# A change to a kernel

A Trainium2 kernel in raw Bass for eight cores. Each change is traced through the code before it is run; then its result is given, and at the end why.

## The inputs

From the reference program:

~~~python
kernel_name = 'mk_seq_preln_d1_jaxref_1024_af4056'
def setup_inputs(seed: int = 0):
    np.random.seed(seed)
    _w = jnp.asarray
    def _L0_attn_setup():
        import jax, jax.numpy as jnp
        import numpy as np
        import math
        HIDDEN = 1024
        HEADS = 16
        HEAD = HIDDEN // HEADS
        B, N = (2, 2048)
        NEG_INF = -10000.0
        key = jax.random.key(seed)
        k1, k2, k3, k4, k5 = jax.random.split(key, 5)
        s = 1.0 / math.sqrt(HIDDEN)
        return {'encodings': jax.random.normal(k1, (B, N, HIDDEN), dtype=jnp.float32), 'attn_w': jax.random.uniform(k2, (3 * HIDDEN, HIDDEN), minval=-s, maxval=s, dtype=jnp.float32), 'attn_b': jax.random.uniform(k3, (3 * HIDDEN,), minval=-s, maxval=s, dtype=jnp.float32), 'out_w': jax.random.uniform(k4, (HIDDEN, HIDDEN), minval=-s, maxval=s, dtype=jnp.float32), 'out_b': jax.random.uniform(k5, (HIDDEN,), minval=-s, maxval=s, dtype=jnp.float32)}
    _L0_attn_in = _L0_attn_setup()
    def _L0_ffn_setup():
        import jax, jax.numpy as jnp
        import numpy as np
        D_MODEL = 1024
        M = 64
        INNER = 16
        key = jax.random.key(seed)
        ks = jax.random.split(key, 9)
        def init(k, shape, fan_in):
            bound = 1.0 / np.sqrt(fan_in)
            return jax.random.uniform(k, shape, jnp.float32, -bound, bound)
        x = jax.random.normal(ks[0], (16, 4096, D_MODEL), dtype=jnp.float32)
        Win = init(ks[1], (D_MODEL, M), D_MODEL)
        bin_ = init(ks[2], (M,), D_MODEL)
        W1 = init(ks[3], (M, INNER), 1)
        b1 = init(ks[4], (M, INNER), 1)
        W2 = init(ks[5], (M, INNER), INNER)
        b2 = init(ks[6], (M,), INNER)
        Wout = init(ks[7], (M, D_MODEL), M)
        bout = init(ks[8], (D_MODEL,), M)
        return {'x': x, 'Win': Win, 'bin_': bin_, 'W1': W1, 'b1': b1, 'W2': W2, 'b2': b2, 'Wout': Wout, 'bout': bout}
    _L0_ffn_in = _L0_ffn_setup()
    _d = {
        "L0_attn_encodings": _L0_attn_in["encodings"],
        "L0_attn_attn_w": _L0_attn_in["attn_w"],
        "L0_attn_attn_b": _L0_attn_in["attn_b"],
        "L0_attn_out_w": _L0_attn_in["out_w"],
        "L0_attn_out_b": _L0_attn_in["out_b"],
        "L0_ffn_Win": _L0_ffn_in["Win"],
        "L0_ffn_bin_": _L0_ffn_in["bin_"],
        "L0_ffn_W1": _L0_ffn_in["W1"],
        "L0_ffn_b1": _L0_ffn_in["b1"],
        "L0_ffn_W2": _L0_ffn_in["W2"],
        "L0_ffn_b2": _L0_ffn_in["b2"],
        "L0_ffn_Wout": _L0_ffn_in["Wout"],
        "L0_ffn_bout": _L0_ffn_in["bout"],
    }
    _x0 = _d["L0_attn_encodings"]
    _d["L0_attn_encodings"] = jax.random.normal(jax.random.fold_in(jax.random.key(seed), 1), (32, 2048, 1024), dtype=_x0.dtype)
    del _x0
    return _d
~~~

## The kernel

This version passes the check below. Parts that the changes do not touch are left out, as marked.

~~~python
import numpy as np
import ml_dtypes
import concourse.bass as bass
import concourse.mybir as mybir
from concourse.bass_utils import run_bass_kernel_spmd
from contextlib import ExitStack
from collections import namedtuple
F32 = mybir.dt.float32
BF16 = mybir.dt.bfloat16
AF = mybir.ActivationFunctionType
ALU = mybir.AluOpType
NSEQ = 4
T = 2048
D = 1024
NH = 16
NP = 8
NG = 4
QB = 512
Step = namedtuple("Step", "kind i a b half")
PSF_KINDS = ("QK", "V", "T1", "T2", "CT", "OP", "SC", "FC", "WO", "BR")
def rounds_of(i):
    nkt = 4 * (i % NG + 1)
    return [(i, u, k0, k0 == 0, k0 + 2 == nkt) for u in range(NP) for k0 in range(0, nkt, 2)]
def tokens(i, nst):
    epi, nx = i - 1, i + 1
    has_n, has_e = nx < nst, 0 <= epi < nst
    C, H = [], []
    def chain(kind, st, a=0, b=0, need=0, side=()):
        C.append((kind, st, a, b, need, list(side)))
    def short(kind, st, a, b, need, side=()):
        H.append((kind, st, a, b, need, list(side)))
    def ls1(t):
        return [("LS", nx, 0, t)] if has_n else []
    def xb(t):
        return [("XB", epi, t, 0)] if has_e else []
    if i == 0:
# ... lines 37 to 44 left out
        lead = len(C)
        C[lead - 8][5].extend(ls1(0) + ls1(1) + [("LR", nx, 0, 0)])
        C[lead - 7][5].extend([("LN", nx, 0, 0)])
        for r in range(2):
            chain("BR", 0, r, 0)
    elif i < nst:
        extra = [ls1(0), ls1(1) + ([("LR", nx, 0, 0)] if has_n else []),
                 xb(0) + ([("LN", nx, 0, 0)] if has_n else []), xb(1)]
        for t in range(4):
            chain("V", i, t, 1, side=extra[t])
        chain("QK", i, 7, 0, side=xb(2))
        chain("QK", i, 7, 1, side=xb(3))
        lead = len(C)
    else:
        lead = 0
    op0 = len(C)
    if has_e:
        for t in range(4):
            for r in range(2):
                chain("OP", epi, t, r)
            C[-1][5].append(("LS", epi, 1, t))
        C[op0 + 3][5].append(("LR", epi, 1, 0))
        C[op0 + 4][5].append(("LN", epi, 1, 0))
        C[op0 + 7][5].append(("LR", epi, 1, 1))
    if has_n:
        for t in range(4):
            for h in range(2):
                side = []
                if h == 1:
                    if t < 2:
                        side.append(("LX", nx, t + 2, 0))
                    elif nx + 1 < nst:
                        side.append(("LX", nx + 1, t - 2, 0))
                    if t == 0:
                        side += [("LN", nx, 0, 1), ("LS", nx, 0, 2)]
                    elif t == 1:
                        side += [("LS", nx, 0, 3), ("LR", nx, 0, 1), ("LN", nx, 0, 2)]
                    elif t == 2:
                        side += [("LN", nx, 0, 3)]
                short("T1", nx, t, h, lead + (2 * t if has_e else 0), side)
    nt1 = len(H)
    if has_n:
        for u in range(3):
            for k in range(2):
                chain("QK", nx, u, k, need=nt1)
    if has_e:
        for t in range(4):
            for h in range(2):
                side = [("LN", epi, 1, t + 1)] if h == 1 and t < 3 else []
                short("T2", epi, t, h, op0 + (6, 7, 9, 10)[t] if has_n else op0 + 8, side)
        chain("SC", epi, need=len(H), side=[("RE", epi, j, 0) for j in range(0 if has_n else 8)])
    v0 = len(C)
    if has_n:
        for t in range(4):
            chain("V", nx, t, 0, need=nt1,
                  side=[("RE", epi, 2 * t + j, 0) for j in range(2)] if has_e else [])
    if has_e:
        chain("FC", epi)
        for t in range(4):
            for r in range(2):
                short("WO", epi, t, r, len(C) + (t if has_n else 0))
    if has_n:
        for u in range(3, 7):
            for k in range(2):
                chain("QK", nx, u, k, need=nt1)
    return C, H
SHORT_NS = {"T1": 240, "T2": 240, "CT": 240, "WO": 216}
CHAIN_NS = 1730
def plan(nst):
    out = []
    def add(kind, i, a=0, b=0, half=-1):
        out.append(Step(kind, i, a, b, half))
    def put(tok, which=None):
        kind, st, a, b, _, side = tok
        if which is None:
            add(kind, st, a, b, 2)
        else:
            add(kind, st, a, b, which)
        if which in (None, 1):
            for k in side:
                add(*k)
    for t in range(4):
        add("LX", 0, t)
    for t in range(4):
# ... lines 129 to 131 left out
        if t == 1:
            add("LN", 0, 0, 0)
    for t in range(4):
        for h in range(2):
            add("T1", 0, t, h, 2)
        if t < 3:
            add("LN", 0, 0, t + 1)
        if t < 2:
            add("LX", 1, t)
    for k in range(2):
        add("QK", 0, 0, k, 2)
    for t in range(4):
        add("V", 0, t, 0, 2)
# ... lines 145 to 147 left out
    for i in range(nst + 1):
        C, H = tokens(i, nst)
        total = len(C) * CHAIN_NS
        rs = rounds_of(i) if i < nst else []
        if i >= 1:
            for t in range(4):
                add("LXR", i - 1, t)
            for t in range(4 if i == nst else 0):
                add("XB", i - 1, t)
        nc_, nh, halfway, spent = 0, 0, False, 0.0
        wts = [1.0 + (0.5 if r[3] else 0.0) for r in rs]
        acc = 0.0
        pend = None
        def take_short():
            nonlocal nh
            if nh < len(H) and H[nh][4] <= nc_:
                put(H[nh])
                nh += 1
                return True
            return False
        def take_half():
            nonlocal nc_, halfway, spent
            if nc_ >= len(C) or C[nc_][4] > nh:
                return False
            put(C[nc_], 1 if halfway else 0)
            spent += CHAIN_NS / 2
            if halfway:
                nc_ += 1
            halfway = not halfway
            return True
        for m, (_, u, k0, first, last) in enumerate(rs):
# ... lines 179 to 182 left out
            if first and (i > 0 or u > 0):
                add("CT", *((i, u - 1) if u else (i - 1, 7)), 0, 2)
            else:
                take_short()
            if first and spent < acc * total - CHAIN_NS / 4:
                take_half()
            add("A", i, n)
            while spent < acc * total - CHAIN_NS / 4:
                if not take_half() and not take_short():
                    break
            n += 1
        if i == nst:
            add("CT", i - 1, 7, 0, 2)
        while nc_ < len(C) or nh < len(H):
            if not take_short():
                assert take_half(), (i, nc_, nh)
        assert not halfway
    return out
class Waiter:
    def __init__(self, engine):
        self.engine = engine
        self.seen = {}
    def wait_ge(self, sem, value):
        if value > self.seen.get(sem.num, 0):
            self.engine.wait_ge(sem, value)
            self.seen[sem.num] = value
def build_program(nseq=NSEQ):
    nc = bass.Bass(target_bir_lowering=False, dynamic_dma_scratch_size=8192)
    def din(name, shape, dt=F32):
        return nc.dram_tensor(name, shape, dt, kind="ExternalInput").ap()
    x_h = din("x", [nseq, T, D])
    out_h = nc.dram_tensor("out", [nseq, T, D], F32, kind="ExternalOutput").ap()
# ... lines 215 to 227 left out
    ident_h = din("ident", [128, 128], BF16)
    tril_h = din("tril", [128, 128], BF16)
    nst = nseq * NG
    steps = plan(nst)
    rounds = [r for i in range(nst) for r in rounds_of(i)]
    with ExitStack() as st:
        def sb(name, shape, dt):
            return st.enter_context(nc.sbuf_tensor(name, shape, dt))
# ... lines 236 to 242 left out
        s_v = sb("s_v", [128, 16 * NH * 65], BF16)
        s_q = sb("s_q", [128, NP * QB], BF16)
        s_xlnT = sb("s_xlnT", [128, 8 * QB], BF16)
        s_ct = [sb(f"s_ct{i}", [128, 8 * QB], BF16) for i in range(2)]
# ... lines 247 to 249 left out
        s_xln = [sb(f"s_xln{i}", [128, 1024], BF16) for i in range(2)]
        s_combn = sb("s_combn", [128, 512], BF16)
# ... lines 252 to 254 left out
        s_id = sb("s_id", [128, 128], BF16)
# ... lines 256 to 263 left out
        s_mv = [sb(f"s_mv{i}", [128, 8], F32) for i in range(2)]
        s_rs = [sb(f"s_rs{i}", [128, 4], F32) for i in range(2)]
        s_rc = sb("s_rc", [128, 8], F32)
        psS = st.enter_context(nc.psum_tensor("psS", [128, 2048], F32))
        psO = st.enter_context(nc.psum_tensor("psO", [128, 1024], F32))
        psF = [st.enter_context(nc.psum_tensor(f"psF{i}", [128, 512], F32)) for i in range(2)]
# ... lines 270 to 283 left out
        def masked_kts(i, k0):
            return [kt for kt in (k0, k0 + 1) if kt >= 4 * (i % NG)]
# ... lines 286 to 289 left out
        def on_act(s):
            return s.kind in ("QK", "V") and s.i % NG in (1, 2) and s.i > 0
        def sem(name):
            return st.enter_context(nc.semaphore(name))
        full = [sem(f"psF{f}_full") for f in range(2)]
        free = [sem(f"psF{f}_free") for f in range(2)]
        scored, expd, masked = sem("scored"), sem("expd"), sem("masked")
        attended, recipd, normed = sem("attended"), sem("recipd"), sem("normed")
# ... lines 298 to 301 left out
        xlnd = [sem(f"xln{k}") for k in range(2)]
        relud, biased = sem("relud"), sem("biased")
        consts, init = sem("consts_in"), sem("init_done")
# ... lines 305 to 312 left out
        def tok0(i):
            return divmod(i, NG)[0], divmod(i, NG)[1] * QB
        def half_cols(buf, h, t):
            return buf[:, 4 * h * QB:4 * (h + 1) * QB].rearrange("p (c t) -> p c t", c=4)[
                :, :, t * 128:(t + 1) * 128]
        def psum_ready(w, key):
            w.wait_ge(full[bank[key]], nth[key] + 1)
        def out_of_psum(w, key):
            w.wait_ge(free[bank[key]], nth[key] + 1)
        def x_source(i, t):
            return (s_xr[t], ld_xr[t], 16) if i == 0 and t >= 2 else (
                s_xl[t % 2], ld_xl[t % 2], 16 * (1 if i == 0 else 2 * i + t // 2))
        def sync(e):
            w = Waiter(e)
            for s in steps:
                i, t = s.i, s.a
                if s.kind == "LX":
                    dst, arrived, _ = x_source(i, t)
                    if i == 1 and t < 2:
                        w.wait_ge(xlnd[0], 2 * t + 2)
                    elif i >= 1:
                        w.wait_ge(xlnd[0], 8 * i + 2 * t - 2 if t >= 2 else 8 * i - 8 + 2 * t + 6)
                    sq, o = tok0(i)
                    e.dma_start(dst[:, :], x_h[sq, o + t * 128:o + (t + 1) * 128, :]).then_inc(arrived, 16)
                elif s.kind == "LXR":
                    if i == 0:
# ... lines 339 to 341 left out
                        else:
                            w.wait_ge(xlnd[0], 2 * t + 2)
# ... lines 344 to 347 left out
                elif s.kind == "WO" and s.b == 1:
# ... lines 349 to 352 left out
            for t in range(4):
                w.wait_ge(stored[t], 16 * nst)
        def tensor(e):
            w = Waiter(e)
            def chain(s, f, lhs, rhs, rows=128):
                for c in range(0 if s.half != 1 else 4, 8 if s.half != 0 else 4):
                    mm = e.matmul(psF[f][0:rows, :], lhs(c), rhs(c), start=c == 0, stop=c == 7,
                                  skip_group_check=True)
                    if c == 7:
                        mm.then_inc(full[f], 1)
            def transposes(f, buf, h):
                pf = psF[f][:, :].bitcast(BF16)
                for c in range(4):
                    cc = 4 * h + c
                    mm = e.transpose(pf[:, c * 128:(c + 1) * 128], buf[:, cc * 128:(cc + 1) * 128], s_id[:, :])
                mm.then_inc(full[f], 1)
            w.wait_ge(consts, 16 * 7)
            for s in steps:
# ... lines 371 to 393 left out
                elif s.kind == "A":
# ... lines 395 to 404 left out
                    for j in range(2):
# ... lines 406 to 412 left out
                        P = s_probs[(a % 2) * 2 + j]
                        for hi in range(2):
                            hh = 2 * u + hi
                            for t in range(m, 4):
                                mm = e.matmul(psO[:, hi * 512 + t * 65:hi * 512 + (t + 1) * 65],
# ... lines 418 to 420 left out
                                              stop=last and j == 1 and t == 3, skip_group_check=True)
                    mm.then_inc(attended, 1)
                elif s.kind == "QK":
                    if i == 0 and s.half != 1:
                        w.wait_ge(ld_wqk[a], 16)
                    for t in range(4):
                        for h in range(2):
                            out_of_psum(w, ("T1", i, t, h))
# ... lines 429 to 431 left out
                elif s.kind == "V":
                    if i == 0 and s.half != 1:
                        w.wait_ge(ld_wv[b], 16)
                    for h in range(2):
                        out_of_psum(w, ("T1", i, a, h))
                    chain(s, f, lambda c: s_xlnT[:, c * QB + a * 128:c * QB + (a + 1) * 128],
                          lambda c: s_wv[:, b * 4096 + c * 512:b * 4096 + (c + 1) * 512])
                elif s.kind == "T1" or s.kind == "T2":
                    k = 0 if s.kind == "T1" else 1
                    w.wait_ge(xlnd[k], 8 * i + 2 * a + b + 1)
                    transposes(f, s_xln[k], b)
                elif s.kind == "CT":
                    w.wait_ge(normed, 2 * (i * NP + a + 1))
                    transposes(f, s_combn, 0)
                elif s.kind == "OP":
                    for u in range(NP):
                        out_of_psum(w, ("CT", i, u, 0))
# ... lines 449 to 451 left out
                elif s.kind == "SC":
                    for t in range(4):
                        for h in range(2):
                            out_of_psum(w, ("T2", i, t, h))
# ... lines 456 to 479 left out
        def evacuate(e, w, s):
            i, a, b = s.i, s.a, s.b
            key = s[:4]
            f = bank[key]
            act = on_act(s)
            if s.kind == "QK":
                dst = (s_k[:, a * T + (i % NG) * QB:a * T + (i % NG + 1) * QB] if b
                       else s_q[:, a * QB:(a + 1) * QB])
                bias = s_bqk[:, a + 8 * b:a + 8 * b + 1]
                w.wait_ge(consts, 16 * 7)
                psum_ready(w, key)
                if act:
                    e.activation(dst, psF[f][:, :], AF.Identity, bias=bias).then_inc(free[f], 1)
                else:
                    e.tensor_scalar(dst, psF[f][:, :], bias, None, ALU.add).then_inc(free[f], 1)
                return
            if s.kind == "V":
                tt = (i % NG) * 4 + a
                dst = s_v[:, (tt * NH + 8 * b) * 65:(tt * NH + 8 * b + 8) * 65].rearrange(
                    "p (h l) -> p h l", l=65)[:, :, 0:64]
                src = psF[f][:, :].rearrange("p (h l) -> p h l", l=64)
            else:
                src = psF[f][:, :].bitcast(BF16)[:, 0:512]
                if s.kind == "CT":
                    dst = s_ct[i % 2][:, a * QB:(a + 1) * QB]
                else:
                    dst = half_cols(s_xlnT if s.kind == "T1" else s_ct[i % 2], b, a)
                    src = src.rearrange("p (c t) -> p c t", c=4)
            psum_ready(w, key)
            if act:
                e.copy(dst, src).then_inc(free[f], 1)
            else:
                e.tensor_copy(dst, src).then_inc(free[f], 1)
        def vector(e):
            w = Waiter(e)
# ... lines 515 to 519 left out
            for s in steps:
                i, a, b = s.i, s.a, s.b
                key = s[:4]
                if s.kind == "A":
# ... lines 524 to 528 left out
                    for hi in range(2):
                        ov = psO[:, hi * 512:hi * 512 + 260].rearrange("p (t l) -> p t l", l=65)
                        e.reciprocal(s_rc[:, hi * 4:hi * 4 + 4].unsqueeze(2), ov[:, :, 64:65]).then_inc(recipd, 1)
                    if unit:
                        psum_ready(w, ("CT", *divmod(unit - 1, NP), 0))
                    for hi in range(2):
                        ov = psO[:, hi * 512:hi * 512 + 260].rearrange("p (t l) -> p t l", l=65)
                        rc = s_rc[:, hi * 4:hi * 4 + 4].unsqueeze(2)
                        dst = s_combn[:, :].rearrange("p (t h l) -> p t h l", t=4, h=2)[:, :, hi, :]
                        w.wait_ge(recipd, 2 * unit + hi + 1)
                        e.tensor_tensor(dst, ov[:, :, 0:64], rc.broadcast_to([128, 4, 64]),
                                        ALU.mult).then_inc(normed, 1)
                elif s.kind == "LS":
                    if a:
# ... lines 543 to 546 left out
                    for h in range(2):
                        if a:
                            out_of_psum(w, ("OP", i, b, h))
                        e.bn_stats(s_st[a][:, b * 12 + h * 6:b * 12 + h * 6 + 6],
                                   src[:, h * 512:(h + 1) * 512]).then_inc(stat[a], 1)
                        nstat[a] += 1
                    w.wait_ge(stat[a], nstat[a])
                    e.bn_aggr(s_mv[a][:, b * 2:b * 2 + 2], s_st[a][:, b * 12:b * 12 + 12]).then_inc(mean[a], 1)
                elif s.kind == "LN":
                    src = s_xr[b] if a else x_source(i, b)[0]
                    w.wait_ge(rstd[a], 2 * i + b // 2 + 1)
                    for h in range(2):
                        if b:
                            psum_ready(w, ("T2" if a else "T1", i, b - 1, h))
                        elif i:
                            psum_ready(w, ("T2" if a else "T1", i - 1, 3, h))
                        e.tensor_scalar(s_xln[a][:, h * 512:(h + 1) * 512], src[:, h * 512:(h + 1) * 512],
                                        s_mv[a][:, b * 2:b * 2 + 1], s_rs[a][:, b:b + 1],
                                        ALU.subtract, ALU.mult).then_inc(xlnd[a], 1)
                elif s.half == 0:
                    continue
                elif s.kind in ("QK", "V", "T1", "T2", "CT"):
                    if not on_act(s):
                        evacuate(e, w, s)
                elif s.kind == "OP" or s.kind == "WO":
                    xr = s_xr[a][:, b * 512:(b + 1) * 512]
                    w.wait_ge(biased, 8 * i + 2 * a + b + 1)
                    psum_ready(w, key)
                    e.tensor_tensor(xr, psF[bank[key]][:, :], xr, ALU.add).then_inc(free[bank[key]], 1)
                elif s.kind == "SC":
                    if i:
                        w.wait_ge(relud, 8 * i)
                    w.wait_ge(consts, 16 * 7)
                    psum_ready(w, key)
                    e.tensor_scalar(s_s[:, :], psF[bank[key]][:, :], s_bin[:, 0:1], None,
                                    ALU.add).then_inc(free[bank[key]], 1)
                elif s.kind == "FC":
                    if i:
# ... lines 585 to 587 left out
                    e.tensor_scalar(s_g[0:64, :], psF[bank[key]][0:64, :], s_b2[:, 0:1], None,
                                    ALU.add).then_inc(free[bank[key]], 1)
                elif s.kind == "BR":
                    psum_ready(w, key)
                    e.tensor_copy(s_ob[:, a * 512:(a + 1) * 512],
                                  psF[bank[key]][:, :]).then_inc(free[bank[key]], 1)
        def scalar(e):
            w = Waiter(e)
            e.dma_start(s_id[:, :], ident_h).then_inc(consts, 16)
            for dst, src in ((s_tril, tril_h), (s_bqk, bqk_h), (s_w1, w1_h), (s_b1, b1_h), (s_bin, bin_h),
                             (s_b2, b2_h)):
                e.dma_start(dst[:, :], src).then_inc(consts, 16)
            for s in steps:
                i, a, b = s.i, s.a, s.b
                if s.kind == "S":
                    _, u, k0, _, _ = rounds[a]
                    for j in range(2):
                        c0 = max(0, k0 + j - 4 * (i % NG)) * 128
                        pv = s_probs[(a % 2) * 2 + j][:, :].rearrange("p (h c) -> p h c", h=2)
                        sv = psS[:, j * 1024:(j + 1) * 1024].rearrange("p (h c) -> p h c", h=2)
                        if a >= 2:
                            w.wait_ge(attended, a - 1)
                        w.wait_ge(scored, 2 * a + j + 1)
                        e.activation(pv[:, :, c0:512], sv[:, :, c0:512], AF.Exp, bias=0.0,
                                     scale=0.125).then_inc(expd, 1)
                elif s.kind == "LR":
                    w.wait_ge(init, 1)
                    w.wait_ge(mean[a], 4 * i + 2 * b + 2)
                    var = s_mv[a][:, b * 4:b * 4 + 4].rearrange("p (j k) -> p j k", k=2)[:, :, 1:2]
                    rs = s_rs[a][:, 2 * b:2 * b + 2]
                    e.activation(rs.unsqueeze(2), var, AF.Ln, bias=s_eps[:, 0:1]).then_inc(lnd[a], 1)
                    w.wait_ge(lnd[a], 2 * i + b + 1)
                    e.activation(rs, rs, AF.Exp, scale=-0.5).then_inc(rstd[a], 1)
                elif s.kind == "RE":
                    out_of_psum(w, ("SC", i, 0, 0))
                    w.wait_ge(consts, 16 * 7)
                    e.activation(s_ct[i % 2][:, a * QB:(a + 1) * QB], s_s[:, :], AF.Relu,
                                 bias=s_b1[:, a:a + 1], scale=s_w1[:, a:a + 1]).then_inc(relud, 1)
                elif s.kind in ("QK", "V", "T1", "T2", "CT") and s.half != 0 and on_act(s):
                    evacuate(e, w, s)
        def gpsimd(e):
            w = Waiter(e)
            def wqk(u):
                e.dma_start(s_wqk[:, u * 2048:(u + 1) * 2048], wqk_h[u]).then_inc(ld_wqk[u], 16)
            def wv(r):
                e.dma_start(s_wv[:, r * 4096:(r + 1) * 4096], wv_h[r]).then_inc(ld_wv[r], 16)
            wqk(0)
            wv(0)
            for u in range(1, 4):
                wqk(u)
            wv(1)
            for u in range(4, 8):
                wqk(u)
            for r in range(2):
                e.dma_start(s_ow[:, r * 4096:(r + 1) * 4096], ow_h[r]).then_inc(ld_ow[r], 16)
            e.dma_start(s_win[:, :].rearrange("p (c f) -> p c f", c=8),
                        win_h.rearrange("(c p) f -> p c f", c=8)).then_inc(ld_ffn, 16)
            e.dma_start(s_fmat[:, :].rearrange("p (c f) -> p c f", c=8),
                        fmat_h.rearrange("(c p) f -> p c f", c=8)).then_inc(ld_ffn, 16)
            e.dma_start(s_wout[:, :], wout_h).then_inc(ld_ffn, 16)
            e.dma_start(bvb[:, 0:8], bv_h).then_inc(ld_row, 16)
            e.dma_start(obr[0:1, 0:1024], ob_h).then_inc(ld_row, 16)
            w.wait_ge(consts, 16 * 7)
            for s in steps:
                i, a, b = s.i, s.a, s.b
                if s.kind == "S":
                    _, u, k0, _, _ = rounds[a]
                    g = i % NG
                    for j in range(2):
                        m = k0 + j - 4 * g
                        if m < 0:
                            continue
                        pv = s_probs[(a % 2) * 2 + j][:, :].rearrange("p (h c) -> p h c", h=2)
                        dg = pv[:, :, m * 128:(m + 1) * 128]
                        tri = s_tril[:, :].unsqueeze(1).broadcast_to([128, 2, 128])
                        w.wait_ge(expd, 2 * a + j + 1)
                        e.tensor_tensor(dg, dg, tri, ALU.mult).then_inc(masked, 1)
                elif s.kind == "XB":
                    for r in range(2):
                        out_of_psum(w, ("BR", 0, r, 0))
                    w.wait_ge(ld_xr[a], 16 * (i + 1 + (a >= 2)))
                    for h in range(2):
                        c = slice(h * 512, (h + 1) * 512)
                        e.tensor_tensor(s_xr[a][:, c], s_xr[a][:, c], s_ob[:, c], ALU.add).then_inc(biased, 1)
# ... lines 672 to 677 left out
def prep_inputs(inputs):
# ... lines 679 to 697 left out
        np.stack([wq, wk], axis=3).transpose(2, 1, 0, 3, 4).reshape(NP, 128, 2048))
    def by_half(w):
        return np.ascontiguousarray(
            w.reshape(8, 128, 2, 512).transpose(2, 1, 0, 3).reshape(2, 128, 4096))
    bqk = np.ascontiguousarray(
        np.concatenate([ab[q_rows].reshape(8, 128), ab[k_rows].reshape(8, 128)], axis=0).T)
    def halves(w):
        return np.ascontiguousarray(
            np.concatenate([w[:, 0::2], w[:, 1::2]], axis=0).astype(np.float32))
# ... lines 707 to 712 left out
    return {
# ... lines 714 to 723 left out
        "ident": np.eye(128, dtype=ml_dtypes.bfloat16),
        "tril": (kk[:, None] <= kk[None, :]).astype(ml_dtypes.bfloat16),
    }
def kernel(**inputs):
    x = np.asarray(inputs["L0_attn_encodings"])
    shared = prep_inputs(inputs)
    nc = build_program(NSEQ)
    in_maps = []
    for core in range(8):
        m = dict(shared)
        m["x"] = np.ascontiguousarray(x[core * NSEQ:(core + 1) * NSEQ])
        in_maps.append(m)
    res = run_bass_kernel_spmd(nc, in_maps, core_ids=list(range(8)))
    return np.concatenate([r["out"] for r in res.results], axis=0)
~~~

## The check

Each version is built for the chip and then run in the instruction-level simulator with its race detector on. The run must end, and the outputs must be finite and agree with the reference within bounds. A version can fail by a data race, a semaphore race, a deadlock, NaN or inf, wrong values, a read of memory that it has not written, or a refusal by the build. The simulator fills memory that was never written with NaN and refuses most reads of bytes that still belong to an earlier tile.

## Change 1, to the kernel above

~~~diff
--- before.py
+++ after.py
@@ -17,7 +17,7 @@
 NG = 4
 QB = 512
 Step = namedtuple("Step", "kind i a b half")
-PSF_KINDS = ("QK", "V", "T1", "T2", "CT", "OP", "SC", "FC", "WO", "BR")
+PSF_KINDS = ("QK", "V", "OP", "SC", "FC", "WO", "BR")
 def rounds_of(i):
     nkt = 4 * (i % NG + 1)
     return [(i, u, k0, k0 == 0, k0 + 2 == nkt) for u in range(NP) for k0 in range(0, nkt, 2)]
@@ -25,14 +25,10 @@
     epi, nx = i - 1, i + 1
     has_n, has_e = nx < nst, 0 <= epi < nst
     C, H = [], []
-    def chain(kind, st, a=0, b=0, need=0, side=()):
-        C.append((kind, st, a, b, need, list(side)))
-    def short(kind, st, a, b, need, side=()):
-        H.append((kind, st, a, b, need, list(side)))
-    def ls1(t):
-        return [("LS", nx, 0, t)] if has_n else []
-    def xb(t):
-        return [("XB", epi, t, 0)] if has_e else []
+    def chain(kind, st, a=0, b=0, side=()):
+        C.append((kind, st, a, b, 0, list(side)))
+    def after(n, *side):
+        C[min(n, len(C) - 1)][5].extend(side)
     if i == 0:
         for u in (1, 2, 3):
             for k in range(2):
@@ -43,17 +39,13 @@
             for k in range(2):
                 chain("QK", 0, u, k)
         lead = len(C)
-        C[lead - 8][5].extend(ls1(0) + ls1(1) + [("LR", nx, 0, 0)])
-        C[lead - 7][5].extend([("LN", nx, 0, 0)])
         for r in range(2):
             chain("BR", 0, r, 0)
     elif i < nst:
-        extra = [ls1(0), ls1(1) + ([("LR", nx, 0, 0)] if has_n else []),
-                 xb(0) + ([("LN", nx, 0, 0)] if has_n else []), xb(1)]
         for t in range(4):
-            chain("V", i, t, 1, side=extra[t])
-        chain("QK", i, 7, 0, side=xb(2))
-        chain("QK", i, 7, 1, side=xb(3))
+            chain("V", i, t, 1)
+        for k in range(2):
+            chain("QK", i, 7, k)
         lead = len(C)
     else:
         lead = 0
@@ -62,65 +54,55 @@
         for t in range(4):
             for r in range(2):
                 chain("OP", epi, t, r)
-            C[-1][5].append(("LS", epi, 1, t))
-        C[op0 + 3][5].append(("LR", epi, 1, 0))
-        C[op0 + 4][5].append(("LN", epi, 1, 0))
-        C[op0 + 7][5].append(("LR", epi, 1, 1))
-    if has_n:
-        for t in range(4):
-            for h in range(2):
-                side = []
-                if h == 1:
-                    if t < 2:
-                        side.append(("LX", nx, t + 2, 0))
-                    elif nx + 1 < nst:
-                        side.append(("LX", nx + 1, t - 2, 0))
-                    if t == 0:
-                        side += [("LN", nx, 0, 1), ("LS", nx, 0, 2)]
-                    elif t == 1:
-                        side += [("LS", nx, 0, 3), ("LR", nx, 0, 1), ("LN", nx, 0, 2)]
-                    elif t == 2:
-                        side += [("LN", nx, 0, 3)]
-                short("T1", nx, t, h, lead + (2 * t if has_e else 0), side)
-    nt1 = len(H)
     if has_n:
         for u in range(3):
             for k in range(2):
-                chain("QK", nx, u, k, need=nt1)
+                chain("QK", nx, u, k)
+    sc = len(C)
     if has_e:
-        for t in range(4):
-            for h in range(2):
-                side = [("LN", epi, 1, t + 1)] if h == 1 and t < 3 else []
-                short("T2", epi, t, h, op0 + (6, 7, 9, 10)[t] if has_n else op0 + 8, side)
-        chain("SC", epi, need=len(H), side=[("RE", epi, j, 0) for j in range(0 if has_n else 8)])
-    v0 = len(C)
+        chain("SC", epi)
     if has_n:
         for t in range(4):
-            chain("V", nx, t, 0, need=nt1,
-                  side=[("RE", epi, 2 * t + j, 0) for j in range(2)] if has_e else [])
+            chain("V", nx, t, 0)
     if has_e:
         chain("FC", epi)
         for t in range(4):
             for r in range(2):
-                short("WO", epi, t, r, len(C) + (t if has_n else 0))
+                H.append(("WO", epi, t, r, len(C) + (t if has_n else 0), []))
     if has_n:
         for u in range(3, 7):
             for k in range(2):
-                chain("QK", nx, u, k, need=nt1)
+                chain("QK", nx, u, k)
+    if has_n:
+        first = lead - 6
+        after(first, ("LS", nx, 0, 0), ("LS", nx, 0, 1), ("LR", nx, 0, 0))
+        after(first + 1, ("LN", nx, 0, 0), ("LX", nx, 2, 0))
+        after(first + 2, ("LN", nx, 0, 1), ("LX", nx, 3, 0))
+        after(lead - 1, ("T1", nx, 0, 0), ("T1", nx, 1, 0), ("LS", nx, 0, 2), ("LS", nx, 0, 3), ("LR", nx, 0, 1))
+        after(lead + 1, ("LN", nx, 0, 2), ("T1", nx, 2, 0))
+        after(lead + 2, ("LN", nx, 0, 3), ("T1", nx, 3, 0))
+        if nx + 1 < nst:
+            after(lead + 4, ("LX", nx + 1, 0, 0), ("LX", nx + 1, 1, 0))
+    if has_e:
+        for t in range(4):
+            after(max(lead - 5, 0) + t, ("XB", epi, t, 0))
+            after(op0 + 2 * t + 1, ("LS", epi, 1, t))
+        after(op0 + 3, ("LR", epi, 1, 0))
+        after(op0 + 4, ("LN", epi, 1, 0), ("T2", epi, 0, 0), ("LN", epi, 1, 1), ("T2", epi, 1, 0))
+        after(op0 + 7, ("LR", epi, 1, 1))
+        after(op0 + 8, ("LN", epi, 1, 2), ("T2", epi, 2, 0), ("LN", epi, 1, 3), ("T2", epi, 3, 0))
+        for j in range(8):
+            after(sc + (j // 2 if has_n else 0), ("RE", epi, j, 0))
     return C, H
-SHORT_NS = {"T1": 240, "T2": 240, "CT": 240, "WO": 216}
 CHAIN_NS = 1730
 def plan(nst):
     out = []
-    def add(kind, i, a=0, b=0, half=-1):
+    def add(kind, i, a=0, b=0, half=2):
         out.append(Step(kind, i, a, b, half))
-    def put(tok, which=None):
+    def put(tok, which=2):
         kind, st, a, b, _, side = tok
-        if which is None:
-            add(kind, st, a, b, 2)
-        else:
-            add(kind, st, a, b, which)
-        if which in (None, 1):
+        add(kind, st, a, b, which)
+        if which:
             for k in side:
                 add(*k)
     for t in range(4):
@@ -129,19 +111,15 @@
         add("LS", 0, 0, t)
         if t % 2:
             add("LR", 0, 0, t // 2)
-        if t == 1:
-            add("LN", 0, 0, 0)
+            for q in (t - 1, t):
+                add("LN", 0, 0, q)
+                add("T1", 0, q)
+    for t in range(2):
+        add("LX", 1, t)
+    for k in range(2):
+        add("QK", 0, 0, k)
     for t in range(4):
-        for h in range(2):
-            add("T1", 0, t, h, 2)
-        if t < 3:
-            add("LN", 0, 0, t + 1)
-        if t < 2:
-            add("LX", 1, t)
-    for k in range(2):
-        add("QK", 0, 0, k, 2)
-    for t in range(4):
-        add("V", 0, t, 0, 2)
+        add("V", 0, t, 0)
     flat = [r for i in range(nst) for r in rounds_of(i)]
     add("S", 0, 0)
     n = 0
@@ -157,7 +135,6 @@
         nc_, nh, halfway, spent = 0, 0, False, 0.0
         wts = [1.0 + (0.5 if r[3] else 0.0) for r in rs]
         acc = 0.0
-        pend = None
         def take_short():
             nonlocal nh
             if nh < len(H) and H[nh][4] <= nc_:
@@ -167,7 +144,7 @@
             return False
         def take_half():
             nonlocal nc_, halfway, spent
-            if nc_ >= len(C) or C[nc_][4] > nh:
+            if nc_ >= len(C):
                 return False
             put(C[nc_], 1 if halfway else 0)
             spent += CHAIN_NS / 2
@@ -180,22 +157,18 @@
             take_short()
             if n + 1 < len(flat):
                 add("S", flat[n + 1][0], n + 1)
-            if first and (i > 0 or u > 0):
-                add("CT", *((i, u - 1) if u else (i - 1, 7)), 0, 2)
-            else:
-                take_short()
-            if first and spent < acc * total - CHAIN_NS / 4:
+            if spent < acc * total - CHAIN_NS / 4 and first:
                 take_half()
             add("A", i, n)
+            if last:
+                add("CT", i, u)
             while spent < acc * total - CHAIN_NS / 4:
-                if not take_half() and not take_short():
+                if not take_half():
                     break
             n += 1
-        if i == nst:
-            add("CT", i - 1, 7, 0, 2)
         while nc_ < len(C) or nh < len(H):
             if not take_short():
-                assert take_half(), (i, nc_, nh)
+                take_half()
         assert not halfway
     return out
 class Waiter:
@@ -207,7 +180,7 @@
             self.engine.wait_ge(sem, value)
             self.seen[sem.num] = value
 def build_program(nseq=NSEQ):
-    nc = bass.Bass(target_bir_lowering=False, dynamic_dma_scratch_size=8192)
+    nc = bass.Bass(target_bir_lowering=False, dynamic_dma_scratch_size=4096)
     def din(name, shape, dt=F32):
         return nc.dram_tensor(name, shape, dt, kind="ExternalInput").ap()
     x_h = din("x", [nseq, T, D])
@@ -225,7 +198,6 @@
     b2_h = din("b2", [64, 1])
     fmat_h = din("fmat", [D, 64])
     wout_h = din("wout_aug", [65, D])
-    ident_h = din("ident", [128, 128], BF16)
     tril_h = din("tril", [128, 128], BF16)
     nst = nseq * NG
     steps = plan(nst)
@@ -247,12 +219,11 @@
         s_probs = [sb(f"s_probs{i}", [128, 1024], BF16) for i in range(4)]
         s_xl = [sb(f"s_xl{i}", [128, 1024], F32) for i in range(2)]
         s_xr = [sb(f"s_xr{i}", [128, 1024], F32) for i in range(4)]
-        s_xln = [sb(f"s_xln{i}", [128, 1024], BF16) for i in range(2)]
-        s_combn = sb("s_combn", [128, 512], BF16)
+        s_xln = [[sb(f"s_xln{i}{k}", [128, 1024], BF16) for k in range(2)] for i in range(2)]
+        s_combn = [sb(f"s_combn{k}", [128, 512], BF16) for k in range(2)]
         s_g = sb("s_g", [65, 512], BF16)
         s_s = sb("s_s", [128, 512], F32)
         s_ob = sb("s_ob", [128, 1024], BF16)
-        s_id = sb("s_id", [128, 128], BF16)
         s_tril = sb("s_tril", [128, 128], BF16)
         s_bqk = sb("s_bqk", [128, 16], F32)
         s_w1 = sb("s_w1", [128, 8], F32)
@@ -301,6 +272,9 @@
         rstd = [sem(f"rstd{k}") for k in range(2)]
         xlnd = [sem(f"xln{k}") for k in range(2)]
         relud, biased = sem("relud"), sem("biased")
+        xt_in = [sem(f"xlnT_from{k}") for k in range(2)]
+        x2t_in = [sem(f"x2lnT_from{k}") for k in range(2)]
+        ct_in = [sem(f"ct_from{k}") for k in range(2)]
         consts, init = sem("consts_in"), sem("init_done")
         ld_xl = [sem(f"xl{t}_in") for t in range(2)]
         ld_xr = [sem(f"xr{t}_in") for t in range(4)]
@@ -312,9 +286,8 @@
         blk = st.enter_context(nc.Block())
         def tok0(i):
             return divmod(i, NG)[0], divmod(i, NG)[1] * QB
-        def half_cols(buf, h, t):
-            return buf[:, 4 * h * QB:4 * (h + 1) * QB].rearrange("p (c t) -> p c t", c=4)[
-                :, :, t * 128:(t + 1) * 128]
+        def token_cols(buf, t):
+            return buf[:, :].rearrange("p (c t) -> p c t", c=8)[:, :, t * 128:(t + 1) * 128]
         def psum_ready(w, key):
             w.wait_ge(full[bank[key]], nth[key] + 1)
         def out_of_psum(w, key):
@@ -329,9 +302,9 @@
                 if s.kind == "LX":
                     dst, arrived, _ = x_source(i, t)
                     if i == 1 and t < 2:
-                        w.wait_ge(xlnd[0], 2 * t + 2)
+                        w.wait_ge(xlnd[0], t + 1)
                     elif i >= 1:
-                        w.wait_ge(xlnd[0], 8 * i + 2 * t - 2 if t >= 2 else 8 * i - 8 + 2 * t + 6)
+                        w.wait_ge(xlnd[0], 4 * i + t - 1)
                     sq, o = tok0(i)
                     e.dma_start(dst[:, :], x_h[sq, o + t * 128:o + (t + 1) * 128, :]).then_inc(arrived, 16)
                 elif s.kind == "LXR":
@@ -340,11 +313,33 @@
                             for r in range(2):
                                 psum_ready(w, ("BR", 0, r, 0))
                         else:
-                            w.wait_ge(xlnd[0], 2 * t + 2)
+                            w.wait_ge(xlnd[0], t + 1)
                     else:
                         w.wait_ge(stored[t], 16 * i)
                     sq, o = tok0(i)
                     e.dma_start(s_xr[t][:, :], x_h[sq, o + t * 128:o + (t + 1) * 128, :]).then_inc(ld_xr[t], 16)
+                elif s.kind == "T1":
+                    w.wait_ge(xlnd[0], 4 * i + t + 1)
+                    if i:
+                        for q in range(4):
+                            psum_ready(w, ("V", i - 1, q, 1))
+                        for k in range(2):
+                            psum_ready(w, ("QK", i - 1, 7, k))
+                    e.dma_start_transpose(token_cols(s_xlnT, t), s_xln[0][t % 2][:, :]).then_inc(xt_in[t % 2], 16)
+                elif s.kind == "T2":
+                    w.wait_ge(xlnd[1], 4 * i + t + 1)
+                    for r in range(2):
+                        psum_ready(w, ("OP", i, t, r))
+                    e.dma_start_transpose(token_cols(s_ct[i % 2], t),
+                                          s_xln[1][t % 2][:, :]).then_inc(x2t_in[t % 2], 16)
+                elif s.kind == "CT":
+                    unit = i * NP + t
+                    w.wait_ge(normed, 2 * (unit + 1))
+                    if i >= 2:
+                        psum_ready(w, ("FC", i - 2, 0, 0))
+                    e.dma_start_transpose(
+                        s_ct[i % 2][:, t * QB:(t + 1) * QB].rearrange("p (t k) -> p t k", t=4),
+                        s_combn[unit % 2][:, :]).then_inc(ct_in[unit % 2], 16)
                 elif s.kind == "WO" and s.b == 1:
                     out_of_psum(w, ("WO", i, t, 0))
                     out_of_psum(w, ("WO", i, t, 1))
@@ -360,13 +355,6 @@
                                   skip_group_check=True)
                     if c == 7:
                         mm.then_inc(full[f], 1)
-            def transposes(f, buf, h):
-                pf = psF[f][:, :].bitcast(BF16)
-                for c in range(4):
-                    cc = 4 * h + c
-                    mm = e.transpose(pf[:, c * 128:(c + 1) * 128], buf[:, cc * 128:(cc + 1) * 128], s_id[:, :])
-                mm.then_inc(full[f], 1)
-            w.wait_ge(consts, 16 * 7)
             for s in steps:
                 i, a, b = s.i, s.a, s.b
                 if s.kind in PSF_KINDS:
@@ -423,36 +411,26 @@
                 elif s.kind == "QK":
                     if i == 0 and s.half != 1:
                         w.wait_ge(ld_wqk[a], 16)
-                    for t in range(4):
-                        for h in range(2):
-                            out_of_psum(w, ("T1", i, t, h))
+                    for k in range(2):
+                        w.wait_ge(xt_in[k], 32 * (i + 1))
                     o = a * 2048 + b * 128
                     chain(s, f, lambda c: s_wqk[:, o + c * 256:o + c * 256 + 128],
                           lambda c: s_xlnT[:, c * QB:(c + 1) * QB])
                 elif s.kind == "V":
                     if i == 0 and s.half != 1:
                         w.wait_ge(ld_wv[b], 16)
-                    for h in range(2):
-                        out_of_psum(w, ("T1", i, a, h))
+                    w.wait_ge(xt_in[a % 2], 32 * i + 16 * (a // 2 + 1))
                     chain(s, f, lambda c: s_xlnT[:, c * QB + a * 128:c * QB + (a + 1) * 128],
                           lambda c: s_wv[:, b * 4096 + c * 512:b * 4096 + (c + 1) * 512])
-                elif s.kind == "T1" or s.kind == "T2":
-                    k = 0 if s.kind == "T1" else 1
-                    w.wait_ge(xlnd[k], 8 * i + 2 * a + b + 1)
-                    transposes(f, s_xln[k], b)
-                elif s.kind == "CT":
-                    w.wait_ge(normed, 2 * (i * NP + a + 1))
-                    transposes(f, s_combn, 0)
                 elif s.kind == "OP":
-                    for u in range(NP):
-                        out_of_psum(w, ("CT", i, u, 0))
+                    for k in range(2):
+                        w.wait_ge(ct_in[k], 64 * (i + 1))
                     ct = s_ct[i % 2]
                     chain(s, f, lambda c: ct[:, c * QB + a * 128:c * QB + (a + 1) * 128],
                           lambda c: s_ow[:, b * 4096 + c * 512:b * 4096 + (c + 1) * 512])
                 elif s.kind == "SC":
-                    for t in range(4):
-                        for h in range(2):
-                            out_of_psum(w, ("T2", i, t, h))
+                    for k in range(2):
+                        w.wait_ge(x2t_in[k], 32 * (i + 1))
                     w.wait_ge(ld_ffn, 48)
                     ct = s_ct[i % 2]
                     chain(s, f, lambda c: s_win[:, c * 128:(c + 1) * 128],
@@ -486,25 +464,17 @@
                 dst = (s_k[:, a * T + (i % NG) * QB:a * T + (i % NG + 1) * QB] if b
                        else s_q[:, a * QB:(a + 1) * QB])
                 bias = s_bqk[:, a + 8 * b:a + 8 * b + 1]
-                w.wait_ge(consts, 16 * 7)
+                w.wait_ge(consts, 16 * 6)
                 psum_ready(w, key)
                 if act:
                     e.activation(dst, psF[f][:, :], AF.Identity, bias=bias).then_inc(free[f], 1)
                 else:
                     e.tensor_scalar(dst, psF[f][:, :], bias, None, ALU.add).then_inc(free[f], 1)
                 return
-            if s.kind == "V":
-                tt = (i % NG) * 4 + a
-                dst = s_v[:, (tt * NH + 8 * b) * 65:(tt * NH + 8 * b + 8) * 65].rearrange(
-                    "p (h l) -> p h l", l=65)[:, :, 0:64]
-                src = psF[f][:, :].rearrange("p (h l) -> p h l", l=64)
-            else:
-                src = psF[f][:, :].bitcast(BF16)[:, 0:512]
-                if s.kind == "CT":
-                    dst = s_ct[i % 2][:, a * QB:(a + 1) * QB]
-                else:
-                    dst = half_cols(s_xlnT if s.kind == "T1" else s_ct[i % 2], b, a)
-                    src = src.rearrange("p (c t) -> p c t", c=4)
+            tt = (i % NG) * 4 + a
+            dst = s_v[:, (tt * NH + 8 * b) * 65:(tt * NH + 8 * b + 8) * 65].rearrange(
+                "p (h l) -> p h l", l=65)[:, :, 0:64]
+            src = psF[f][:, :].rearrange("p (h l) -> p h l", l=64)
             psum_ready(w, key)
             if act:
                 e.copy(dst, src).then_inc(free[f], 1)
@@ -529,12 +499,12 @@
                     for hi in range(2):
                         ov = psO[:, hi * 512:hi * 512 + 260].rearrange("p (t l) -> p t l", l=65)
                         e.reciprocal(s_rc[:, hi * 4:hi * 4 + 4].unsqueeze(2), ov[:, :, 64:65]).then_inc(recipd, 1)
-                    if unit:
-                        psum_ready(w, ("CT", *divmod(unit - 1, NP), 0))
+                    if unit >= 2:
+                        w.wait_ge(ct_in[unit % 2], 16 * (unit // 2))
                     for hi in range(2):
                         ov = psO[:, hi * 512:hi * 512 + 260].rearrange("p (t l) -> p t l", l=65)
                         rc = s_rc[:, hi * 4:hi * 4 + 4].unsqueeze(2)
-                        dst = s_combn[:, :].rearrange("p (t h l) -> p t h l", t=4, h=2)[:, :, hi, :]
+                        dst = s_combn[unit % 2][:, :].rearrange("p (t h l) -> p t h l", t=4, h=2)[:, :, hi, :]
                         w.wait_ge(recipd, 2 * unit + hi + 1)
                         e.tensor_tensor(dst, ov[:, :, 0:64], rc.broadcast_to([128, 4, 64]),
                                         ALU.mult).then_inc(normed, 1)
@@ -555,17 +525,18 @@
                 elif s.kind == "LN":
                     src = s_xr[b] if a else x_source(i, b)[0]
                     w.wait_ge(rstd[a], 2 * i + b // 2 + 1)
+                    done = x2t_in[b % 2] if a else xt_in[b % 2]
+                    if i or b >= 2:
+                        w.wait_ge(done, 32 * i + 16 * (b // 2))
                     for h in range(2):
-                        if b:
-                            psum_ready(w, ("T2" if a else "T1", i, b - 1, h))
-                        elif i:
-                            psum_ready(w, ("T2" if a else "T1", i - 1, 3, h))
-                        e.tensor_scalar(s_xln[a][:, h * 512:(h + 1) * 512], src[:, h * 512:(h + 1) * 512],
-                                        s_mv[a][:, b * 2:b * 2 + 1], s_rs[a][:, b:b + 1],
-                                        ALU.subtract, ALU.mult).then_inc(xlnd[a], 1)
+                        norm = e.tensor_scalar(s_xln[a][b % 2][:, h * 512:(h + 1) * 512],
+                                               src[:, h * 512:(h + 1) * 512],
+                                               s_mv[a][:, b * 2:b * 2 + 1], s_rs[a][:, b:b + 1],
+                                               ALU.subtract, ALU.mult)
+                    norm.then_inc(xlnd[a], 1)
                 elif s.half == 0:
                     continue
-                elif s.kind in ("QK", "V", "T1", "T2", "CT"):
+                elif s.kind in ("QK", "V"):
                     if not on_act(s):
                         evacuate(e, w, s)
                 elif s.kind == "OP" or s.kind == "WO":
@@ -576,7 +547,7 @@
                 elif s.kind == "SC":
                     if i:
                         w.wait_ge(relud, 8 * i)
-                    w.wait_ge(consts, 16 * 7)
+                    w.wait_ge(consts, 16 * 6)
                     psum_ready(w, key)
                     e.tensor_scalar(s_s[:, :], psF[bank[key]][:, :], s_bin[:, 0:1], None,
                                     ALU.add).then_inc(free[bank[key]], 1)
@@ -593,7 +564,6 @@
                                   psF[bank[key]][:, :]).then_inc(free[bank[key]], 1)
         def scalar(e):
             w = Waiter(e)
-            e.dma_start(s_id[:, :], ident_h).then_inc(consts, 16)
             for dst, src in ((s_tril, tril_h), (s_bqk, bqk_h), (s_w1, w1_h), (s_b1, b1_h), (s_bin, bin_h),
                              (s_b2, b2_h)):
                 e.dma_start(dst[:, :], src).then_inc(consts, 16)
@@ -620,10 +590,10 @@
                     e.activation(rs, rs, AF.Exp, scale=-0.5).then_inc(rstd[a], 1)
                 elif s.kind == "RE":
                     out_of_psum(w, ("SC", i, 0, 0))
-                    w.wait_ge(consts, 16 * 7)
+                    w.wait_ge(consts, 16 * 6)
                     e.activation(s_ct[i % 2][:, a * QB:(a + 1) * QB], s_s[:, :], AF.Relu,
                                  bias=s_b1[:, a:a + 1], scale=s_w1[:, a:a + 1]).then_inc(relud, 1)
-                elif s.kind in ("QK", "V", "T1", "T2", "CT") and s.half != 0 and on_act(s):
+                elif s.kind in ("QK", "V") and s.half != 0 and on_act(s):
                     evacuate(e, w, s)
         def gpsimd(e):
             w = Waiter(e)
@@ -647,7 +617,7 @@
             e.dma_start(s_wout[:, :], wout_h).then_inc(ld_ffn, 16)
             e.dma_start(bvb[:, 0:8], bv_h).then_inc(ld_row, 16)
             e.dma_start(obr[0:1, 0:1024], ob_h).then_inc(ld_row, 16)
-            w.wait_ge(consts, 16 * 7)
+            w.wait_ge(consts, 16 * 6)
             for s in steps:
                 i, a, b = s.i, s.a, s.b
                 if s.kind == "S":
@@ -721,7 +691,6 @@
         "b2": np.ascontiguousarray(b2.reshape(64, 1)),
         "fmat": fmat.reshape(D, 64),
         "wout_aug": np.ascontiguousarray(np.concatenate([wout, bout.reshape(1, D)], axis=0)),
-        "ident": np.eye(128, dtype=ml_dtypes.bfloat16),
         "tril": (kk[:, None] <= kk[None, :]).astype(ml_dtypes.bfloat16),
     }
 def kernel(**inputs):
~~~

### Trace

1. The diff, in order.
 - `PSF_KINDS` loses T1, T2, CT: psF banks serve only QK, V, OP, SC, FC, WO, BR.
 - `tokens`: `short`, `ls1`, `xb` and the `need` counts go; sides are attached by `after(n, ...)`; H holds only WO.
 - `plan`: CT moves after the last A of a unit; T1 moves into the prologue's LS loop; the closing CT goes.
 - DMA scratch drops from 8192 to 4096; `s_id` and `ident_h` go; `s_xln` and `s_combn` become pairs.
 - New semaphores `xt_in`, `x2t_in`, `ct_in`; `xlnd` now rises once per tile.
 - `sync` issues three kinds of `dma_start_transpose`; `tensor` loses its transposes.
 - `evacuate`, `vector`, `scalar` and `gpsimd` follow; `consts` waits become 96.

2. Constants. `scalar` now issues six DMAs on `consts`, 6*16 = 96, matching `16 * 6`. The identity's only reader, `transposes`, is gone, and with it the `consts` wait in `tensor`; the printed PE operands need none of those tensors. Closed.

3. Space per partition: `s_xln` +4096, `s_combn` +1024, `s_id` -256, scratch -4096: net +768 bytes. The total cannot be formed from the printed lines.

4. Transpose operands. The Trainium skill's DMA page asks for HWDGE, an SBUF destination, 2-byte dtype and partitions in multiples of 16. All three go from `sync`, are BF16 and use 128 partitions. Input [128,1024] goes to [128,8,128], and [128,512] to [128,4,128]. One issuing queue means one transposing stream, so the page's warning about two streams is met.

5. Could two DMAs share one semaphore in flight? `xt_in[0]` takes t=0 and t=2. T1(i,2) waits `xlnd[0]` >= 4i+3, whose LN waits `xt_in[0]` >= 32i+16, the full count of t=0. T1(i+1,0) follows LN with 32(i+1). `x2t_in` is the same. `ct_in[unit%2]`: unit 2 waits 16, unit 3 waits 16, unit 127 waits 16*63. OP's 64(i+1) is four units per parity. One at a time each; closed.

6. Overwrites by the transposes. T1(i) waits for the last V and QK chains of i-1, and PE matmuls complete in order, so `s_xlnT` is free. T2(i,t) waits OP(i,t,0) and OP(i,t,1), the only readers of token tile t in `s_ct`. CT(i) waits FC(i-2), the last reader of that buffer. `s_xl`: LX(nx,2) waits 4nx+1, which is LN(nx,0); LX(nx+1,1) waits 4nx+4, LN(nx,3). LN increments only on its second half, and VectorE's queue is strict FIFO. These hold.

7. Order at i=0. C has 18 lead chains (four lines are partly left out; QK and V fill them), BR at 18 and 19, QK(1,0,0) at 20. `after(lead + 2)` puts LN(1,0,3) and T1(1,3) behind C[20], though QK(1,0,0) needs `xt_in[1]` >= 64. Does `vector` block first? QK with i=1 is `on_act`, so `vector` skips it and reaches LN(1,0,3). LR(1,0,1) sits at lead-1, ahead on `scalar`. With 76 halves over 16 rounds, halves 41 and 42 fall in the same `while` loop if the left-out `acc` line adds each weight's share, so no A stands between. PE stalls, then proceeds.

8. A middle trip, i=5: lead=6, op0=6. T1(6,0) follows QK(5,7,1) at 5; T1(6,3) at 8; QK(6,0,0) at 14. LS of tiles 0 and 1 at 7 and 9, then LR at 9, LN and T2 of tiles 0, 1 at 10; tiles 2, 3 at 14. SC stands at 20. XB(4,t) at 1..4, once. Every wait looks backward.

9. The last trip, i=nst=16: `has_n` false, lead=0, op0=0. C is OP 0..7, SC at 8, FC at 9, so sc=8. `after(op0 + 8, ("LN", epi, 1, 2), ("T2", epi, 2, 0), ...)` lands on C[8], which is SC itself. `put` adds SC first and its sides afterwards. On PE, SC waits `x2t_in[k]` >= 32*16 = 512, which needs T2(15,2) and T2(15,3). Those wait `xlnd[1]` from LN(15,1,2) and LN(15,1,3). On `vector`, the SC step stands before those LN steps and runs `psum_ready(w, key)`, waiting for PE's SC. PE waits on sync, sync on `vector`, `vector` on PE: a cycle that holds on every schedule. The removed code kept T2 ahead of SC with `need=len(H)`.

10. Is anything met before that cycle? XB at i=16: `plan` still holds, untouched, `for t in range(4 if i == nst else 0): add("XB", i - 1, t)`. The old `tokens` added XB only for 0 < i < nst. The new `has_e` block adds `after(max(lead - 5, 0) + t, ("XB", epi, t, 0))`, which for lead=0 lands on C[0..3]. So XB(15,t) appears twice.

11. The effect of the repeat. `gpsimd` adds `s_ob` in place into `s_xr[a]`; its waits are BR's `free` and `ld_xr[a]` >= 16*(16 + (a>=2)), both already met by the first set. Nothing makes the second set wait for `vector`. OP(15,a,b) waits `biased` >= 8*15+2a+b+1, between 121 and 128, exactly the first set's increments. The second set brings 129 to 136, and no OP waits for those. OP reads and writes `s_xr[a][:, b*512:(b+1)*512]`, the same bytes as the second XB. Two engines thus write the same SBUF with no order either way; LS and LN on those tiles read them too. No left-out line stands in the quoted XB or OP branches.

12. Which is met first? OP(15,0,0) needs `ct_in` of 1024 and `biased` of 121; both arrive. The second XB on `gpsimd` is gated by nothing on PE or `vector`. Both run before `vector` sticks at SC, eight chains later. The unordered pair therefore executes ahead of the hang. Had both been absent, the doubled bias would also alter values.

13. Forecast: two certain faults, both in the final stage. The race between the duplicated XB and OP on `s_xr` precedes the SC cycle in execution, so a data race is the likelier first report, with deadlock next. Earlier stages appear sound; the unseen SBUF total is a small remaining doubt.

Verdict before the run: it fails with a data race (chance of passing: 3 in 100).

### Result

The version deadlocked.

~~~text
DeadlockException: Deadlock detected!
simulate(): machine quiescent with 5 timeline(s) still parked — deadlock:
  Core 0: SP waits for DVE, DVE waits for PE, PE waits for SP.
  Core 0: SP is stuck at I-1114 (EventSemaphore, just before kernel.py:333): xln1 (Sem119) is 58 and must be >= 59. DVE I-26819 (TensorScalarPtr, kernel.py:532) would add 1, but comes 5 instructions after I-26814, where DVE is stuck; 5 more instructions would add to it.
  Core 0: DVE is stuck at I-26814 (EventSemaphore, just before kernel.py:552): psF0_full (Sem100) is 325 and must be >= 326. PE I-23414 (Matmult, kernel.py:354) would add 1, but comes 70 instructions after I-23344, where PE is stuck; 13 more instructions would add to it.
  Core 0: PE is stuck at I-23344 (EventSemaphore, just before kernel.py:354): x2lnT_from0 (Sem124) is 464 and must be >= 480. SP I-1117 (DmaTransposeAnt, kernel.py:333) would add 16, but comes 3 instructions after I-1114, where SP is stuck; 2 more instructions would add to it.
  Core 0: PL is stuck at I-28150 (EventSemaphore, just before kernel.py:634): expd (Sem105) is 1268 and must be >= 1277. ACT I-5114 (Activation, kernel.py:581) would add 1, but comes 2 instructions after I-5112, where ACT is stuck; 11 more instructions would add to it.
  Core 0: ACT is stuck at I-5112 (EventSemaphore, just before kernel.py:581): attended (Sem107) is 632 and must be >= 633. PE I-23366 (Matmult, kernel.py:405) would add 1, but comes 22 instructions after I-23344, where PE is stuck; 7 more instructions would add to it.
~~~

## Trying a fix

Step 9's cycle, one trip earlier: `x2lnT_from0` 480 and `xln1` 59 mean epoch 14, trip 15, where C[op0 + 8] is already SC. LN and T2 of tiles 2, 3 must precede SC whenever `has_n` is false. Step 10's second XB set at trip 16 must also go.

~~~diff
--- before.py
+++ after.py
@@ -86,10 +86,11 @@
     if has_e:
         for t in range(4):
-            after(max(lead - 5, 0) + t, ("XB", epi, t, 0))
+            if i < nst:
+                after(max(lead - 5, 0) + t, ("XB", epi, t, 0))
             after(op0 + 2 * t + 1, ("LS", epi, 1, t))
         after(op0 + 3, ("LR", epi, 1, 0))
         after(op0 + 4, ("LN", epi, 1, 0), ("T2", epi, 0, 0), ("LN", epi, 1, 1), ("T2", epi, 1, 0))
         after(op0 + 7, ("LR", epi, 1, 1))
-        after(op0 + 8, ("LN", epi, 1, 2), ("T2", epi, 2, 0), ("LN", epi, 1, 3), ("T2", epi, 3, 0))
+        after(op0 + (8 if has_n else 7), ("LN", epi, 1, 2), ("T2", epi, 2, 0), ("LN", epi, 1, 3), ("T2", epi, 3, 0))
         for j in range(8):
             after(sc + (j // 2 if has_n else 0), ("RE", epi, j, 0))
~~~

In trips 15 and 16 the LN and T2 steps now follow OP(epi,3,1), LS of tile 3 and LR(epi,1,1), and stand before SC, so every wait looks backward. The loop in `plan` alone supplies XB(15,t), ending `biased` at 128. No bytes or semaphores are added. The remaining risk is a race or wrong value that the deadlock hid, perhaps around the transposes or in left-out lines; passing is likelier than not. Chance of passing: 82 in 100.

The patched version passed the check.

The pass confirms that LN and T2 of tiles 2 and 3 before SC in trips 15 and 16 end the cycle; the patched version was not run on a chip. The patch cures the fault and gives up nothing of the change; with `has_n` true the index is unchanged. The guard on XB was not tested alone, so its need is not proven by a run. Removing the XB loop in `plan` would also leave one set.

## Why change 1 failed

The deciding rule is from the code: `put` emits a chain before its sides, and every engine walks `steps` in that order. A side that a chain consumes must hang on an earlier chain when an engine waits at that chain before it carries out the side or something that the side waits for. SC is such a case, because `vector` waits for SC and also computes the LN. Step 7's QK(1,0,0) is not, because `vector` skips that chain. Before the change, `need=len(H)` held SC back.

A chip would hang too: no semaphore in the cycle can rise, and the Trainium skill's page on debugging hangs names unsatisfiable semaphore waits as a cause.

The trace in hindsight. Steps 8 and 9 left out i=15. Step 9 found the right cycle but took "The last trip, i=nst=16" as the only stage with `has_n` false. Since nx = i+1, `nx < nst` already fails at i=15. Running `tokens(15, 16)` by hand would have shown it.

Step 12's "Both run before `vector` sticks at SC" is therefore false, as is its "The unordered pair therefore executes ahead of the hang", and step 13's ranking falls with them: DVE sticks a stage before the duplicated XB steps. Step 13's "both in the final stage" and "Earlier stages appear sound" are false too, since the SC cycle already closes at i=15. Step 9's wait for 512 is not the one reported, which belongs to the stage before.

The second fault of steps 10 and 11 is real in the code, but the failing run never reached it. The patched version does not have it: the guard `if i < nst:` keeps `tokens` from adding XB at i=16, and `plan` adds it once.

To carry over. When side steps are placed by index behind chains, evaluate the index in each stage where a conditional block drops out, here i=0, i=nst-1 and i=nst, and check that no side lands behind a chain that consumes it where an engine waits at that chain before it carries out the side or something that the side waits for. Rank faults only after finding the earliest stage in which each occurs.
